# A change to a kernel

A Trainium2 kernel in raw Bass. Each change is traced through the code before it is run; then its result is given, and at the end why.

## The inputs

From the reference program:

~~~python
kernel_name = 'mk_conv_seq_d1_conv_nchw128_1a1f66'
_drawn_inputs = setup_inputs
def setup_inputs(seed: int = 0):
    np.random.seed(seed)
    _w = jnp.asarray
    def _rec_inputs():
        import jax
        import jax.numpy as jnp
        _gk = jax.random.key(seed)
        x = -0.0003957 + 1 * jax.random.normal(jax.random.fold_in(_gk, 1), (32, 128, 56, 56), jnp.float32)
        return x
    x = _rec_inputs()
    def _L0_conv_setup():
        import jax, jax.numpy as jnp
        import numpy as np
        POOL_K = 8
        THRESH = 0.05
        EPS = 1e-05
        def _round_ste(x):
            return x + jax.lax.stop_gradient(jnp.round(x) - x)
        def _quant_act_uint(x, scale, bits):
            n = 2.0 ** bits - 1.0
            return jnp.clip(_round_ste(x / scale), 0.0, n) * scale
        def _quant_weight_per_oc(w, bits):
            n = 2.0 ** (bits - 1) - 1.0
            s = jnp.max(jnp.abs(w), axis=(1, 2, 3), keepdims=True) / n
            return jnp.clip(_round_ste(w / s), -n, n) * s
        def _conv(x, w):
            return jax.lax.conv_general_dilated(x, w, window_strides=(1, 1), padding=((1, 1), (1, 1)), dimension_numbers=('NCHW', 'OIHW', 'NCHW'))
        def _predictor_mask(x):
            B, C, H, W = x.shape
            pooled = x.reshape(B, C, H // POOL_K, POOL_K, W // POOL_K, POOL_K).mean(axis=(3, 5))
            m = pooled >= THRESH
            m = jnp.repeat(jnp.repeat(m, POOL_K, axis=2), POOL_K, axis=3)
            return jax.lax.stop_gradient(m)
        key = jax.random.key(seed)
        k1, k2, k3 = jax.random.split(key, 3)
        x = jax.random.normal(k1, (32, 128, 56, 56), jnp.float32)
        w_high = jax.random.normal(k2, (128, 128, 3, 3), jnp.float32) * 0.05
        w_low = jax.random.normal(k3, (128, 128, 3, 3), jnp.float32) * 0.05
        return {'x': x, 'w_high': w_high, 'w_low': w_low, 'act_scale_high': jnp.float32(0.02), 'act_scale_low': jnp.float32(0.04)}
    _L0_conv_all = _L0_conv_setup()
    _L0_conv_in = {k: v for k, v in _L0_conv_all.items() if k in ('w_high', 'w_low', 'act_scale_high', 'act_scale_low', )}
    del _L0_conv_all
    return {
        "x": x,
        "L0_conv_w_high": _L0_conv_in["w_high"],
        "L0_conv_w_low": _L0_conv_in["w_low"],
        "L0_conv_act_scale_high": _L0_conv_in["act_scale_high"],
        "L0_conv_act_scale_low": _L0_conv_in["act_scale_low"],
    }
def setup_inputs(seed=0):
    import zlib
    import numpy as np
    out = dict(_drawn_inputs(seed))
    spreads = {}
    factors = {}
    for name, (base, spread) in spreads.items():
        noise = np.random.default_rng([zlib.crc32(name.encode()), seed]).standard_normal(out[name].shape)
        drawn = base * np.exp(spread * noise) if base else spread * noise
        out[name] = jnp.asarray(drawn.astype(out[name].dtype))
    for name, factor in factors.items():
        out[name] = (out[name] * factor).astype(out[name].dtype)
    return out
~~~

## The kernel

This version passes the check below. Parts that the changes do not touch are left out, as marked.

~~~python
from contextlib import ExitStack
import concourse.bass as bass
from concourse import mybir
ALU = mybir.AluOpType
ACT = mybir.ActivationFunctionType
AX = mybir.AxisListType
F32 = mybir.dt.float32
F16 = mybir.dt.float16
I16 = mybir.dt.int16
POOL = 8
THRESH = 0.05
# ... lines 12 to 18 stand in the diff
    assert C == P and OC == P and H == 56 and W == 56 and B % 2 == 0 and B >= 6
    BY, BX = H // POOL, W // POOL
    HW = H * W
# ... lines 22 to 39 stand in the diff
    xd = x.rearrange("b c h w -> b c (h w)")
    yd = y.rearrange("b c h w -> b c (h w)")
    with ExitStack() as ctx:
        def sb(name, shape, dt):
            return ctx.enter_context(nc.sbuf_tensor(name, shape, dt))
        def sem(name):
            return ctx.enter_context(nc.semaphore(name))
        psum = ctx.enter_context(nc.psum_tensor("psum", [P, 8, 512], F32))
        BANK = [{"A": 4 * s, "B": 4 * s + 1, "T": 4 * s + 2,
# ... lines 49 to 67 stand in the diff
        wraw = {k: sb(f"wraw_{k}", [P, TAPS, C], F32) for k in "hl"}
        wint = {k: sb(f"wint_{k}", [P, TAPS, C], I16) for k in "hl"}
        wq = {k: sb(f"wq_{k}", [P, MATS, C], F16) for k in "hl"}
        wT = {k: sb(f"wT_{k}", [P, MATS, OC], F16) for k in "hl"}
# ... lines 72 to 78 stand in the diff
        neg_q_eps = {k: sb(f"neg_q_eps_{k}", [P, 1], F32) for k in "hl"}
        w_max = {k: sb(f"w_max_{k}", [P, 1], F32) for k in "hl"}
        w_scale = {k: sb(f"w_scale_{k}", [P, 1], F32) for k in "hl"}
        w_inv = {k: sb(f"w_inv_{k}", [P, 1], F32) for k in "hl"}
        ones = sb("ones", [P, 1], F16)
        one = sb("one", [P, 1], F32)
        out_scale = {k: sb(f"out_scale_{k}", [P, 1], F32) for k in "hl"}
        inv_high = sb("inv_high", [P, 1], F32)
        ratio = sb("ratio", [P, 1], F32)
        eps_sum = {k: sb(f"eps_sum_{k}", [P, 1], F32) for k in "hl"}
        bias_part = {k: sb(f"bias_part_{k}", [P, 1], F32) for k in "hl"}
        bias = sb("bias", [P, 1], F32)
        s_scales = sem("scales_loaded")
        s_w = {k: sem(f"w_loaded_{k}") for k in "hl"}
        s_ident = sem("ident_ready")
        s_chain = {e: sem(f"setup_chain_{e}") for e in ("vector", "gpsimd")}
        s_w_inv = {k: sem(f"w_inv_ready_{k}") for k in "hl"}
        s_act = sem("act_scales_ready")
        s_border = [sem(f"borders_ready{p}") for p in range(2)]
        s_w_sum = {k: sem(f"w_sum_ready_{k}") for k in "hl"}
        s_eps_sum = {k: sem(f"eps_sum_ready_{k}") for k in "hl"}
        s_out_scales = sem("out_scales_ready")
        s_ratio = sem("ratio_ready")
        s_bias = sem("bias_ready")
        s_wq = {k: sem(f"wq_ready_{k}") for k in "hl"}
        s_wt = {k: sem(f"w_transposed_{k}") for k in "hl"}
        s_wT = {k: sem(f"wT_ready_{k}") for k in "hl"}
        s_x_start = sem("x_start_loaded")
        s_x = [sem(f"x_loaded{p}") for p in range(2)]
        s_pooled = sem("x_pooled")
        s_chosen = sem("blocks_chosen")
        s_mask = {k: sem(f"mask_ready_{k}") for k in "hl"}
        s_round = {k: sem(f"rounded_ready_{k}") for k in "hl"}
        s_clip = {k: sem(f"clipped_ready_{k}") for k in "hl"}
        s_plane = {k: sem(f"plane_ready_{k}") for k in "hl"}
        s_diff = {k: sem(f"differences_ready_{k}") for k in "hl"}
        s_upper = sem("upper_ready")
        s_lower = sem("lower_ready")
        s_neg = sem("neg_out_scale_ready")
# ... lines 118 to 124 stand in the diff
        s_stored = [sem(f"y_stored{p}") for p in range(2)]
        block = ctx.enter_context(nc.Block())
        def rows(buf, at, stride, count):
            flat = buf[:, :]
            return bass.AP(flat.tensor, flat.offset + at, [list(flat.ap[0]), [stride, count], [1, W]])
# ... lines 130 to 142 stand in the diff
            return band in FAST and not first_image(n)
# ... lines 144 to 156 stand in the diff
        def setup_link(eng, name):
            count = [0]
            def link(ins):
                count[0] += 1
                ins.then_inc(s_chain[name], 1)
                eng.wait_ge(s_chain[name], count[0])
            return link
# ... lines 164 to 169 stand in the diff
            sp.dma_start(xbuf[0][:, cut:HW], xd[0, :, cut:HW]).then_inc(s_x[0], 16)
            sp.dma_start(xbuf[1][:, :], xd[1, :, :]).then_inc(s_x[1], 16)
            def value(n, v):
# ... lines 173 to 204 stand in the diff
        def _(pool):
            nc.gpsimd.memset(zero[:, :], 0.0).then_inc(s_ident, 1)
            nc.gpsimd.memset(ones[:, :], 1.0).then_inc(s_ident, 1)
# ... lines 208 to 213 left out
            def borders(p):
                for k in "lh":
# ... lines 216 to 218 left out
                    for part in (top, sides, bottom):
# ... lines 220 to 222 left out
                        nc.gpsimd.tensor_scalar(part, src, neg_q_eps[k][:, 0:1], 1.0, ALU.add, ALU.mult
                                                ).then_inc(s_border[p], 1)
                    closing = rowsum[k][p][:, PAIRS * PITCH:PAIRS * PITCH + 2]
                    nc.gpsimd.tensor_scalar(closing, zero[:, :].to_broadcast(list(closing.shape)),
                                            neg_q_eps[k][:, 0:1], 2.0, ALU.add, ALU.mult).then_inc(s_border[p], 1)
            link = setup_link(pool, "gpsimd")
# ... lines 229 to 235 stand in the diff
            for k in "lh":
                pool.wait_ge(s_eps_sum[k], 1)
                link(nc.gpsimd.tensor_tensor(bias_part[k][:, :], eps_sum[k][:, :], out_scale[k][:, :], ALU.mult))
            nc.gpsimd.tensor_tensor(bias[:, :], bias_part["h"][:, :], bias_part["l"][:, :], ALU.add
                                    ).then_inc(s_bias, 1)
        @block.tensor
        def _(pe):
            pe.wait_ge(s_ident, 5)
            def turn_weights(k, m):
                t0, t1 = TURNS[m]
                bank = psum[:, TURN_BANKS[k][m], :].bitcast(F16)
                for t in range(t0, t1):
                    last = nc.tensor.transpose(bank[:, (t - t0) * OC:(t - t0 + 1) * OC], wq[k][:, t, :], ident[:, :])
                last.then_inc(s_wt[k], 1)
            def sum_weights(k):
                pe.wait_ge(s_wT[k], 2)
                for t in range(TAPS):
# ... lines 253 to 307 stand in the diff
            def body(i, p, _):
                n = 2 * i + p
                if early(n):
                    pe.wait_ge(s_border[p], BORDERS)
                for pair in range(BANDS // 2):
                    if first_image(n) and pair == 0:
                        pe.wait_ge(s_wT["l"], 2)
                        low(n, p, 0)
                        pe.wait_ge(s_wq["h"], 3)
                        turn_weights("h", 0)
# ... lines 318 to 329 stand in the diff
                        if k == "l":
                            pe.wait_ge(s_eps_sum["l"], 1)
                        else:
                            pe.wait_ge(s_wT["l"], 3)
# ... lines 334 to 364 stand in the diff
                bank = psum[:, TURN_BANKS[k][m], :].bitcast(F16)
                nc.scalar.copy(wT[k][:, t0:t1, :], bank[:, 0:(t1 - t0) * OC].rearrange("p (t o) -> p t o", o=OC)
                               ).then_inc(s_wT[k], 1)
            act.wait_ge(s_ident, 4)
            nc.scalar.activation(warm[:, :], zero[:, :], ACT.Relu)
# ... lines 370 to 439 stand in the diff
                    if k == "l":
                        link(last)
                    else:
                        last.then_inc(s_act, 1)
            def weights(k):
# ... lines 445 to 449 left out
                nc.vector.reciprocal(w_inv[k][:, :], w_scale[k][:, :]).then_inc(s_w_inv[k], 1)
# ... lines 451 to 456 left out
                for at, of in ((G21, 6), (G01, 0)):
                    nc.vector.tensor_tensor(wq[k][:, at:at + 3, :], wq[k][:, of:of + 3, :], wq[k][:, 3:6, :],
                                            ALU.subtract).then_inc(s_wq[k], 1)
            def fast_weights(k):
                dve.wait_ge(s_wq[k], 1)
                nc.vector.tensor_tensor(outer_taps[k][:, :, :], wq[k][:, 0:3, :], wq[k][:, 6:9, :], ALU.add
                                        ).then_inc(s_taps[k], 1)
                nc.vector.tensor_scalar(half_taps[k][:, :, :], wq[k][:, 3:6, :], 0.5, None, ALU.mult
                                        ).then_inc(s_taps[k], 1)
                dve.wait_ge(s_taps[k], 2)
                for at, op in ((GP, ALU.add), (GM, ALU.subtract)):
                    nc.vector.scalar_tensor_tensor(wq[k][:, at:at + 3, :], outer_taps[k][:, :, :], 0.5,
                                                   half_taps[k][:, :, :], ALU.mult, op).then_inc(s_wq[k], 1)
            def low_ratio():
                dve.wait_ge(s_out_scales, 2)
                link(nc.vector.reciprocal(inv_high[:, :], out_scale["h"][:, :]))
                nc.vector.tensor_tensor(ratio[:, :], out_scale["l"][:, :], inv_high[:, :], ALU.mult
# ... lines 474 to 630 stand in the diff
    import concourse.bacc as bacc
    from concourse.bass_utils import run_bass_kernel_spmd
# ... lines 633 to 644 stand in the diff
    y = nc.dram_tensor("y", (b, arrays["w_high"].shape[0], h, w), F32, kind="ExternalOutput").ap()
    conv_program(nc, *args, y)
    result = run_bass_kernel_spmd(nc, [arrays], core_ids=[0])
    return result.results[0]["y"]
~~~

## The check

Each version is built for the chip and then run in the instruction-level simulator with its race detector on. The run must end, and the outputs must be finite and agree with the reference within bounds. A version can fail by a data race, a semaphore race, a deadlock, NaN or inf, wrong values, a read of memory that it has not written, or a refusal by the build. The simulator fills memory that was never written with NaN and refuses most reads of bytes that still belong to an earlier tile.

## Change 1, to the kernel above

~~~diff
--- before.py
+++ after.py
@@ -12,7 +12,7 @@
 EPS = 1e-5
 TAPS = 9
 BITS = {"h": (8, 8), "l": (4, 4)}
-def conv_program(nc, x, w_high, w_low, scale_high, scale_low, y):
+def conv_program(nc, x, w_high, w_low, scales, y):
     B, C, H, W = x.shape
     OC = w_high.shape[0]
     P = 128
@@ -22,18 +22,17 @@
     PITCH = W + 2
     PLANE = (H + 2) * PITCH + 4
     PAIRS = H // 2
-    BANDS = 4
-    T_ROWS = PAIRS // BANDS
-    N = T_ROWS * W
-    assert N <= 512
+    BAND = ((0, 8), (8, 8), (16, 4), (20, 8))
+    BANDS = len(BAND)
+    N_MAX = 8 * W
+    assert N_MAX <= 512 and sum(count for _, count in BAND) == PAIRS
     SUMS = PAIRS * PITCH + 2
-    CUT = (0, 4, BY)
+    CUT = (0, 3, BY)
     PART = [(CUT[q], CUT[q + 1]) for q in range(2)]
     FAST = (3,)
     MATS = TAPS + 12
     G21, G01, GP, GM = TAPS, TAPS + 3, TAPS + 6, TAPS + 9
     FIRST_MATS = TAPS + 6
-    OUTER = 2 * T_ROWS * PITCH + 2
     INNER_PITCH = PITCH + 2
     BORDERS = 8
     TILES = 3
@@ -49,19 +48,19 @@
                  "M0": 4 * s, "M3": 4 * s + 1, "M1": 4 * s + 2, "M2": 4 * s + 3} for s in range(2)]
         xbuf = [sb(f"xbuf{p}", [P, HW], F32) for p in range(2)]
         ybuf = [sb(f"ybuf{p}", [P, HW], F32) for p in range(2)]
-        rounded = {k: sb(f"rounded_{k}", [P, HW], I16) for k in "hl"}
+        rounded = {k: [sb(f"rounded_{k}{p}", [P, HW], I16) for p in range(2)] for k in "hl"}
         clipped = {k: sb(f"clipped_{k}", [P, HW], F16) for k in "hl"}
         plane = {k: [sb(f"plane_{k}{p}", [P, PLANE], F16) for p in range(2)] for k in "hl"}
         rowsum = {k: [sb(f"rowsum_{k}{p}", [P, SUMS], F16) for p in range(2)] for k in "hl"}
-        outer = {k: {b: [sb(f"outer_{k}{b}{p}", [P, OUTER], F16) for p in range(2)] for b in FAST} for k in "hl"}
-        inner = {k: {b: [sb(f"inner_{k}{b}{p}", [P, T_ROWS * INNER_PITCH], F16) for p in range(2)] for b in FAST}
+        outer = {k: {b: [sb(f"outer_{k}{b}{p}", [P, 2 * BAND[b][1] * PITCH + 2], F16) for p in range(2)] for b in FAST} for k in "hl"}
+        inner = {k: {b: [sb(f"inner_{k}{b}{p}", [P, BAND[b][1] * INNER_PITCH], F16) for p in range(2)] for b in FAST}
                  for k in "hl"}
         pooled = sb("pooled", [P, BY * BX], F32)
         chosen = sb("chosen", [P, BY * BX], F16)
-        mask = {k: sb(f"mask_{k}", [P, BY, W], F16) for k in "hl"}
-        shared = [sb(f"shared{s}", [P, N], F32) for s in range(2)]
-        upper = sb("upper", [P, N], F32)
-        lower = sb("lower", [P, N], F32)
+        mask = {k: [sb(f"mask_{k}{p}", [P, BY, W], F16) for p in range(2)] for k in "hl"}
+        shared = [sb(f"shared{s}", [P, N_MAX], F32) for s in range(2)]
+        upper = sb("upper", [P, N_MAX], F32)
+        lower = sb("lower", [P, N_MAX], F32)
         outer_taps = {k: sb(f"outer_taps_{k}", [P, 3, C], F16) for k in "hl"}
         half_taps = {k: sb(f"half_taps_{k}", [P, 3, C], F16) for k in "hl"}
         neg_out_scale = sb("neg_out_scale", [P, 1], F32)
@@ -72,7 +71,8 @@
         ident = sb("ident", [P, P], F16)
         zero = sb("zero", [P, 1], F16)
         warm = sb("warm", [P, 1], F16)
-        act_scale = {k: sb(f"act_scale_{k}", [P, 1], F32) for k in "hl"}
+        act_scales_sb = sb("act_scales", [P, 2], F32)
+        act_scale = {k: act_scales_sb[:, j:j + 1] for j, k in enumerate("lh")}
         inv_act = {k: sb(f"inv_act_{k}", [P, 1], F32) for k in "hl"}
         eps_int = {k: sb(f"eps_int_{k}", [P, 1], I16) for k in "hl"}
         q_eps = {k: sb(f"q_eps_{k}", [P, 1], F32) for k in "hl"}
@@ -118,7 +118,9 @@
         s_taps = {k: sem(f"tap_sums_ready_{k}") for k in "hl"}
         s_rowsum = {k: sem(f"rowsum_ready_{k}") for k in "hl"}
         s_low = sem("low_product")
+        s_low_inner = sem("low_inner_products")
         s_scaled = sem("low_scaled")
+        s_scaled_inner = sem("low_inner_scaled")
         s_high = sem("high_product")
         s_shared = sem("shared_ready")
         s_out = sem("y_rows_ready")
@@ -130,13 +132,20 @@
         PRODUCTS = {"T": ((None, 3),), "A": ((0, 0), (2, G21)), "B": ((1, G01), (3, 6)),
                     "M1": ((None, GP),), "M2": (("d1-d2", GM),), "M0": (("d0-d2", 0),), "M3": (("d1-d3", 6),)}
         def moving(k, p, band, row, dx):
+            t0, count = BAND[band]
             if row == "d1-d2":
-                return rows(inner[k][band][p], 1 + dx, INNER_PITCH, T_ROWS)
+                return rows(inner[k][band][p], 1 + dx, INNER_PITCH, count)
             if row in ("d0-d2", "d1-d3"):
-                return rows(outer[k][band][p], (row == "d1-d3") * PITCH + 1 + dx, 2 * PITCH, T_ROWS)
+                return rows(outer[k][band][p], (row == "d1-d3") * PITCH + 1 + dx, 2 * PITCH, count)
             if row is None:
-                return rows(rowsum[k][p], band * T_ROWS * PITCH + 1 + dx, PITCH, T_ROWS)
-            return rows(plane[k][p], (2 * band * T_ROWS + row) * PITCH + 1 + dx, 2 * PITCH, T_ROWS)
+                return rows(rowsum[k][p], t0 * PITCH + 1 + dx, PITCH, count)
+            return rows(plane[k][p], (2 * t0 + row) * PITCH + 1 + dx, 2 * PITCH, count)
+        def columns(band):
+            return BAND[band][1] * W
+        def fast_index(n, band):
+            return len(FAST) * (n - 1) + FAST.index(band)
+        def prepared(n, q=1):
+            return n + 1 + q
         def first_image(n):
             return isinstance(n, int) and n == 0
         def fast(n, band):
@@ -144,13 +153,13 @@
         def early(n):
             return isinstance(n, int) and n < 2
         def over_images(eng, body):
-            body(0, 0, True)
-            body(0, 1, True)
+            body(0, 0, 2)
+            body(0, 1, 2)
             with eng.Fori(1, B // 2 - 1) as i:
-                body(i, 0, True)
-                body(i, 1, True)
-            body(B // 2 - 1, 0, True)
-            body(B // 2 - 1, 1, False)
+                body(i, 0, 2)
+                body(i, 1, 2)
+            body(B // 2 - 1, 0, 1)
+            body(B // 2 - 1, 1, 0)
         TURN_BANKS = {"l": (3, 7, 3), "h": (4, 5, 3)}
         TURNS = ((0, 8), (8, FIRST_MATS), (FIRST_MATS, MATS))
         w_sum = {"l": psum[:, 3, 0:1], "h": psum[:, 7, 0:1]}
@@ -164,6 +173,7 @@
         @block.sync
         def _(sp):
             cut = PART[0][1] * POOL * W
+            sp.dma_start(act_scales_sb[:, :], scales).then_inc(s_scales, 16)
             sp.dma_start(wraw["l"][:, :, :], w_low).then_inc(s_w["l"], 16)
             sp.dma_start(xbuf[0][:, 0:cut], xd[0, :, 0:cut]).then_inc(s_x_start, 16)
             sp.dma_start(wraw["h"][:, :, :], w_high).then_inc(s_w["h"], 16)
@@ -173,32 +183,34 @@
                 return v if isinstance(n, int) else sp.snap(v)
             def load_after(i, p):
                 n = 2 * i + p
-                sp.wait_ge(s_pooled, value(n, 2 * n + 2))
+                sp.wait_ge(s_pooled, value(n, prepared(n)))
                 sp.wait_ge(s_round["l"], value(n, 2 * n + 2))
                 sp.wait_ge(s_round["h"], value(n, 2 * n + 2))
                 sp.dma_start(xbuf[p][:, :], xd[bass.ds(2 * i + p + 2, 1), :, :].rearrange("b c n -> (b c) n")
                              ).then_inc(s_x[p], 16)
-            half = HW // 2
+            half = 2 * BAND[2][0] * W
+            PARTS = ((0, half), (half, HW))
             def store(i, p, part):
                 n = 2 * i + p
+                a, b = PARTS[part]
                 sp.wait_ge(s_out, 8 * n + 4 * part + 4)
-                sp.dma_start(yd[bass.ds(n, 1), :, part * half:(part + 1) * half].rearrange("b c n -> (b c) n"),
-                             ybuf[p][:, part * half:(part + 1) * half]).then_inc(s_stored[p], 16)
+                sp.dma_start(yd[bass.ds(n, 1), :, a:b].rearrange("b c n -> (b c) n"), ybuf[p][:, a:b]
+                             ).then_inc(s_stored[p], 16)
             load_after(0, 0)
+            load_after(0, 1)
             def step(i, p, load=True):
                 store(i, p, 0)
                 if load:
-                    load_after(i + p, 1 - p)
+                    load_after(i + 1, p)
                 store(i, p, 1)
             step(0, 0)
             step(0, 1)
             with sp.Fori(1, B // 2 - 2) as i:
                 step(i, 0)
                 step(i, 1)
-            step(B // 2 - 2, 0)
-            step(B // 2 - 2, 1, load=False)
-            step(B // 2 - 1, 0, load=False)
-            step(B // 2 - 1, 1, load=False)
+            for i in range(B // 2 - 2, B // 2):
+                step(i, 0, load=False)
+                step(i, 1, load=False)
             sp.wait_ge(s_stored[0], 32 * (B // 2))
             sp.wait_ge(s_stored[1], 32 * (B // 2))
         @block.gpsimd
@@ -229,7 +241,7 @@
             borders(0)
             for k in "lh":
                 pool.wait_ge(s_w_inv[k], 1)
-                nc.gpsimd.tensor_tensor(out_scale[k][:, :], w_scale[k][:, :], act_scale[k][:, :], ALU.mult
+                nc.gpsimd.tensor_tensor(out_scale[k][:, :], w_scale[k][:, :], act_scale[k], ALU.mult
                                         ).then_inc(s_out_scales, 1)
             borders(1)
             pool.wait_ge(s_out_scales, 2)
@@ -253,55 +265,59 @@
                     last = nc.tensor.matmul(w_sum[k], wT[k][:, t, :], ones[:, :], start=(t == 0), stop=(t == TAPS - 1))
                 last.then_inc(s_w_sum[k], 1)
             def products(k, p, band, tile):
-                out = psum[:, BANK[band % 2][tile], 0:N]
+                out = psum[:, BANK[band % 2][tile], 0:columns(band)]
                 parts = [(row, mat + dx, dx) for row, mat in PRODUCTS[tile] for dx in range(3)]
                 for j, (row, mat, dx) in enumerate(parts):
                     last = nc.tensor.matmul(out, wT[k][:, mat, :], moving(k, p, band, row, dx),
                                             start=(k == "l" and j == 0), stop=(j == len(parts) - 1),
                                             skip_group_check=True)
                 return last
+            def wait_prepared(signal, n, band):
+                if first_image(n):
+                    pe.wait_ge(signal, 1 if band == 0 else 2)
+                elif band == 0:
+                    pe.wait_ge(signal, prepared(n))
             def low(n, p, band):
                 g = BANDS * n + band
                 new = not (first_image(n) and band < 2)
+                wait_prepared(s_rowsum["l"], n, band)
+                if new:
+                    pe.wait_ge(s_shared, g - 1)
                 if fast(n, band):
                     if early(n):
                         pe.wait_ge(s_wT["l"], 3)
-                    pe.wait_ge(s_diff["l"], 2 * (len(FAST) * (n - 1) + FAST.index(band) + 1))
-                    pe.wait_ge(s_shared, g - 1)
+                    pe.wait_ge(s_diff["l"], 2 * fast_index(n, band) + 2)
                     products("l", p, band, "M1")
+                    products("l", p, band, "M2").then_inc(s_low_inner, 1)
                     pe.wait_ge(s_out, 2 * g - 3)
-                    products("l", p, band, "M2")
                     products("l", p, band, "M0")
                     pe.wait_ge(s_out, 2 * g - 2)
                     products("l", p, band, "M3").then_inc(s_low, 1)
-                    return
-                if band % 2 == 0:
-                    pe.wait_ge(s_rowsum["l"], 2 * n + band // 2 + 1)
-                if new:
-                    pe.wait_ge(s_shared, g - 1)
-                products("l", p, band, "T")
-                if new:
-                    pe.wait_ge(s_out, 2 * g - 3)
-                products("l", p, band, "A")
-                if new:
-                    pe.wait_ge(s_out, 2 * g - 2)
-                products("l", p, band, "B").then_inc(s_low, 1)
+                else:
+                    products("l", p, band, "T")
+                    if new:
+                        pe.wait_ge(s_out, 2 * g - 3)
+                    products("l", p, band, "A")
+                    if new:
+                        pe.wait_ge(s_out, 2 * g - 2)
+                    products("l", p, band, "B").then_inc(s_low, 1)
             def high(n, p, band):
                 g = BANDS * n + band
-                if band % 2 == 0:
-                    pe.wait_ge(s_rowsum["h"], 2 * n + band // 2 + 1)
-                pe.wait_ge(s_scaled, g + 1)
+                wait_prepared(s_rowsum["h"], n, band)
                 if fast(n, band):
                     if early(n):
                         pe.wait_ge(s_wT["h"], 3)
-                    pe.wait_ge(s_diff["h"], 2 * (len(FAST) * (n - 1) + FAST.index(band) + 1))
+                    pe.wait_ge(s_diff["h"], 2 * fast_index(n, band) + 2)
+                    pe.wait_ge(s_scaled_inner, fast_index(n, band) + 1)
                     products("h", p, band, "M1").then_inc(s_high, 1)
                     products("h", p, band, "M2")
+                    pe.wait_ge(s_scaled, g + 1)
                     products("h", p, band, "M0").then_inc(s_high, 1)
                     products("h", p, band, "M3").then_inc(s_high, 1)
-                    return
-                for tile in "TAB":
-                    products("h", p, band, tile).then_inc(s_high, 1)
+                else:
+                    pe.wait_ge(s_scaled, g + 1)
+                    for tile in "TAB":
+                        products("h", p, band, tile).then_inc(s_high, 1)
             pe.wait_ge(s_wq["l"], 3)
             turn_weights("l", 0)
             turn_weights("l", 1)
@@ -318,12 +334,14 @@
                         turn_weights("h", 1)
                         sum_weights("l")
                         sum_weights("h")
+                        high(n, p, 0)
                         low(n, p, 1)
+                        high(n, p, 1)
                     else:
                         low(n, p, 2 * pair)
                         low(n, p, 2 * pair + 1)
-                    high(n, p, 2 * pair)
-                    high(n, p, 2 * pair + 1)
+                        high(n, p, 2 * pair)
+                        high(n, p, 2 * pair + 1)
                     if first_image(n):
                         k = "lh"[pair]
                         pe.wait_ge(s_wq[k], 5)
@@ -334,31 +352,36 @@
                         turn_weights(k, 2)
             over_images(pe, body)
         def elements(q):
+            if q is None:
+                return slice(0, HW)
             return slice(PART[q][0] * POOL * W, PART[q][1] * POOL * W)
         @block.scalar
         def _(act):
-            for k, scale in (("l", scale_low), ("h", scale_high)):
-                act.dma_start(act_scale[k][:, :], scale.to_broadcast([P, 1])).then_inc(s_scales, 16)
             def quantise(k, i, p, q):
                 n = 2 * i + p
                 if first_image(n):
+                    part = elements(q)
                     if q == 0:
                         act.wait_ge(s_x_start, 16)
                     else:
                         act.wait_ge(s_x[p], 16)
                 else:
+                    part = slice(q * HW // 2, (q + 1) * HW // 2)
                     if q == 0:
                         act.wait_ge(s_x[p], 16 * i + 16)
-                    act.wait_ge(s_clip[k], 2 * n - 1 + q)
-                nc.scalar.activation(rounded[k][:, elements(q)], xbuf[p][:, elements(q)], ACT.Relu,
+                        if not early(n):
+                            act.wait_ge(s_clip[k], prepared(n - 2))
+                nc.scalar.activation(rounded[k][p][:, part], xbuf[p][:, part], ACT.Relu,
                                      scale=inv_act[k][:, 0:1]).then_inc(s_round[k], 1)
-            def masks(n, a0, a1):
+            def masks(n, p, q=None):
+                a0, a1 = (0, BY) if q is None else PART[q]
+                act.wait_ge(s_chosen, prepared(n, 1 if q is None else q))
                 for k, sign, offset in (("l", -1.0, one[:, 0:1]), ("h", 1.0, 0.0)):
-                    if not first_image(n):
-                        act.wait_ge(s_plane[k], 2 * n)
-                    nc.scalar.activation(mask[k][:, a0:a1, :].rearrange("p a (b x) -> p (a b) x", x=POOL),
+                    if not early(n):
+                        act.wait_ge(s_plane[k], prepared(n - 2))
+                    nc.scalar.activation(mask[k][p][:, a0:a1, :].rearrange("p a (b x) -> p (a b) x", x=POOL),
                                          chosen[:, a0 * BX:a1 * BX].unsqueeze(2).to_broadcast([P, (a1 - a0) * BX, POOL]),
-                                         ACT.Identity, scale=sign, bias=offset).then_inc(s_mask[k], a1 - a0)
+                                         ACT.Identity, scale=sign, bias=offset).then_inc(s_mask[k], 1)
             def turned_weights(k, m):
                 t0, t1 = TURNS[m]
                 act.wait_ge(s_wt[k], m + 1)
@@ -370,70 +393,92 @@
             act.wait_ge(s_act, 1)
             quantise("l", 0, 0, 0)
             quantise("h", 0, 0, 0)
-            act.wait_ge(s_chosen, 1)
-            masks(0, *PART[0])
-            for k in "lh":
-                turned_weights(k, 0)
-                turned_weights(k, 1)
+            masks(0, 0, 0)
+            for m in range(2):
+                turned_weights("l", m)
             quantise("l", 0, 0, 1)
             quantise("h", 0, 0, 1)
-            act.wait_ge(s_chosen, 2)
-            masks(0, *PART[1])
+            for m in range(2):
+                turned_weights("h", m)
+            def scale_banks(bank, count, band):
+                banks = psum[:, bank:bank + count, 0:columns(band)]
+                return nc.scalar.activation(banks, banks, ACT.Identity, scale=ratio[:, 0:1])
             def low_scaled(n, band):
                 g = BANDS * n + band
+                first = BANK[band % 2]["A"]
                 if first_image(n) and band == 0:
                     act.wait_ge(s_ratio, 1)
-                act.wait_ge(s_low, g + 1)
-                tiles = TILES + fast(n, band)
-                banks = psum[:, 4 * (band % 2):4 * (band % 2) + tiles, 0:N]
-                nc.scalar.activation(banks, banks, ACT.Identity, scale=ratio[:, 0:1]).then_inc(s_scaled, 1)
+                if fast(n, band):
+                    act.wait_ge(s_low_inner, fast_index(n, band) + 1)
+                    scale_banks(first + 2, 2, band).then_inc(s_scaled_inner, 1)
+                    act.wait_ge(s_low, g + 1)
+                    scale_banks(first, 2, band).then_inc(s_scaled, 1)
+                else:
+                    act.wait_ge(s_low, g + 1)
+                    scale_banks(first, 3, band).then_inc(s_scaled, 1)
             def shared_tile(n, band):
                 g = BANDS * n + band
                 if first_image(n) and band == 0:
                     act.wait_ge(s_bias, 1)
                 act.wait_ge(s_high, TILES * g + 1)
-                nc.scalar.activation(shared[band % 2][:, :], psum[:, BANK[band % 2]["T"], 0:N], ACT.Identity,
-                                     bias=bias[:, 0:1], scale=out_scale["h"][:, 0:1]).then_inc(s_shared, 1)
-            def body(i, p, after):
+                nc.scalar.activation(shared[band % 2][:, 0:columns(band)], psum[:, BANK[band % 2]["T"], 0:columns(band)],
+                                     ACT.Identity, bias=bias[:, 0:1], scale=out_scale["h"][:, 0:1]
+                                     ).then_inc(s_shared, 1)
+            def body(i, p, ahead):
                 n = 2 * i + p
-                ahead = (i + p, 1 - p)
-                if after:
-                    quantise("l", *ahead, 0)
-                low_scaled(n, 0)
                 if first_image(n):
+                    low_scaled(n, 0)
                     for k in "lh":
                         act.wait_ge(s_w_sum[k], 1)
                         nc.scalar.activation(eps_sum[k][:, :], w_sum[k], ACT.Identity, scale=q_eps[k][:, 0:1]
                                              ).then_inc(s_eps_sum[k], 1)
-                if after:
-                    quantise("l", *ahead, 1)
+                    masks(0, 0, 1)
+                    shared_tile(n, 0)
+                    quantise("l", 0, 1, 0)
+                    quantise("l", 0, 1, 1)
+                    low_scaled(n, 1)
+                    quantise("h", 0, 1, 0)
+                    shared_tile(n, 1)
+                    quantise("h", 0, 1, 1)
+                    turned_weights("l", 2)
+                    masks(1, 1)
+                    for q in range(2):
+                        quantise("l", 1, 0, q)
+                    low_scaled(n, 2)
+                    low_scaled(n, 3)
+                    shared_tile(n, 2)
+                    shared_tile(n, 3)
+                    for q in range(2):
+                        quantise("h", 1, 0, q)
+                    turned_weights("h", 2)
+                    return
+                if ahead > 0:
+                    masks(n + 1, 1 - p)
+                if ahead > 1:
+                    quantise("l", i + 1, p, 0)
+                low_scaled(n, 0)
+                if ahead > 1:
+                    quantise("l", i + 1, p, 1)
                 low_scaled(n, 1)
                 shared_tile(n, 0)
-                if after:
-                    quantise("h", *ahead, 0)
+                if ahead > 1:
+                    quantise("h", i + 1, p, 0)
                 shared_tile(n, 1)
-                if first_image(n):
-                    turned_weights("l", 2)
-                if after:
-                    quantise("h", *ahead, 1)
+                if ahead > 1:
+                    quantise("h", i + 1, p, 1)
                 low_scaled(n, 2)
-                if after:
-                    act.wait_ge(s_chosen, n + 3)
-                    masks(n + 1, 0, BY)
                 low_scaled(n, 3)
                 shared_tile(n, 2)
                 shared_tile(n, 3)
-                if first_image(n):
-                    turned_weights("h", 2)
             over_images(act, body)
         @block.vector
         def _(dve):
             link = setup_link(dve, "vector")
             def act_scales():
-                dve.wait_ge(s_scales, 32)
+                dve.wait_ge(s_scales, 16)
                 for k in "lh":
                     top = 2.0 ** BITS[k][0] - 1.0
-                    link(nc.vector.reciprocal(inv_act[k][:, :], act_scale[k][:, :]))
+                    link(nc.vector.reciprocal(inv_act[k][:, :], act_scale[k]))
                     link(nc.vector.tensor_scalar(eps_int[k][:, :], inv_act[k][:, :], EPS, 0.0, ALU.mult, ALU.max))
                     link(nc.vector.tensor_scalar(q_eps[k][:, :], eps_int[k][:, :], top, None, ALU.min))
                     last = nc.vector.tensor_scalar(neg_q_eps[k][:, :], q_eps[k][:, :], -1.0, None, ALU.mult)
@@ -474,157 +519,169 @@
                                         ).then_inc(s_ratio, 1)
                 nc.vector.tensor_scalar(neg_out_scale[:, :], out_scale["h"][:, :], -1.0, None, ALU.mult
                                         ).then_inc(s_neg, 1)
-            def pool_part(i, p, q):
+            def pool_blocks(i, p, q=None):
                 n = 2 * i + p
-                a0, a1 = PART[q]
+                a0, a1 = (0, BY) if q is None else PART[q]
                 if first_image(n) and q == 0:
                     dve.wait_ge(s_x_start, 16)
-                elif first_image(n) or q == 0:
+                else:
                     dve.wait_ge(s_x[p], 16 * i + 16)
                 nc.vector.tensor_reduce(
                     pooled[:, a0 * BX:a1 * BX].rearrange("p (a b) -> p a b", b=BX),
                     xbuf[p][:, elements(q)].rearrange("p (a y b x) -> p a b y x", y=POOL, b=BX, x=POOL),
                     AX.XY, ALU.add).then_inc(s_pooled, 1)
-            def choose(n, a0, a1, pooled_parts):
-                dve.wait_ge(s_pooled, pooled_parts)
+            def choose(n, q=None):
+                a0, a1 = (0, BY) if q is None else PART[q]
+                dve.wait_ge(s_pooled, prepared(n, 1 if q is None else q))
                 if not first_image(n):
                     for k in "hl":
-                        dve.wait_ge(s_mask[k], BY * n)
+                        dve.wait_ge(s_mask[k], prepared(n - 1))
                 nc.vector.tensor_scalar(chosen[:, a0 * BX:a1 * BX], pooled[:, a0 * BX:a1 * BX], 1.0 / POOL ** 2, THRESH,
                                         ALU.mult, ALU.is_ge).then_inc(s_chosen, 1)
-            def clip(k, n, q):
-                dve.wait_ge(s_round[k], 2 * n + q + 1)
-                nc.vector.tensor_scalar(clipped[k][:, elements(q)], rounded[k][:, elements(q)],
+            def clip(k, n, p, q=None):
+                dve.wait_ge(s_round[k], 2 * n + 2 if q is None else q + 1)
+                nc.vector.tensor_scalar(clipped[k][:, elements(q)], rounded[k][p][:, elements(q)],
                                         2.0 ** BITS[k][0] - 1.0, q_eps[k][:, 0:1], ALU.min, ALU.subtract
                                         ).then_inc(s_clip[k], 1)
-            def apply_mask(k, n, p, q):
-                a0, a1 = PART[q]
-                dve.wait_ge(s_clip[k], 2 * n + q + 1)
-                dve.wait_ge(s_mask[k], BY * n + (a1 if first_image(n) else BY))
+            def apply_mask(k, n, p, q=None):
+                a0, a1 = (0, BY) if q is None else PART[q]
+                dve.wait_ge(s_clip[k], prepared(n, 1 if q is None else q))
+                dve.wait_ge(s_mask[k], prepared(n, 1 if q is None else q))
                 if not early(n):
                     dve.wait_ge(s_high, TILES * BANDS * (n - 1))
                 nc.vector.tensor_tensor(
                     rows(plane[k][p], (a0 * POOL + 1) * PITCH + 2, PITCH, (a1 - a0) * POOL
                          ).rearrange("p (a y) w -> p a y w", y=POOL),
                     clipped[k][:, elements(q)].rearrange("p (a y w) -> p a y w", y=POOL, w=W),
-                    mask[k][:, a0:a1, :].unsqueeze(2).to_broadcast([P, a1 - a0, POOL, W]),
+                    mask[k][p][:, a0:a1, :].unsqueeze(2).to_broadcast([P, a1 - a0, POOL, W]),
                     ALU.mult).then_inc(s_plane[k], 1)
-            def row_sums(k, n, p, q):
-                t0, t1 = PART[q][0] * POOL // 2, PART[q][1] * POOL // 2
+            def row_sums(k, n, p, q=None):
+                a0, a1 = (0, BY) if q is None else PART[q]
+                t0, t1 = a0 * POOL // 2, a1 * POOL // 2
                 if early(n):
                     dve.wait_ge(s_border[p], BORDERS)
-                dve.wait_ge(s_plane[k], 2 * n + q + 1)
+                dve.wait_ge(s_plane[k], prepared(n, 1 if q is None else q))
                 flat = plane[k][p][:, :]
                 def source(r):
                     return bass.AP(flat.tensor, flat.offset + (2 * t0 + r) * PITCH,
                                    [list(flat.ap[0]), [2 * PITCH, t1 - t0], [1, PITCH]])
                 nc.vector.tensor_tensor(rowsum[k][p][:, t0 * PITCH:t1 * PITCH].rearrange("p (t w) -> p t w", w=PITCH),
                                         source(1), source(2), ALU.add).then_inc(s_rowsum[k], 1)
-            def differences(k, n, p):
+            def differences(k, n, p, band):
                 if early(n):
                     dve.wait_ge(s_border[p], BORDERS)
-                dve.wait_ge(s_plane[k], 2 * n + 2)
+                dve.wait_ge(s_plane[k], prepared(n))
                 flat = plane[k][p][:, :]
-                for band in FAST:
-                    r0 = 2 * band * T_ROWS
-                    at = r0 * PITCH
-                    nc.vector.tensor_tensor(outer[k][band][p][:, :], flat[:, at:at + OUTER],
-                                            flat[:, at + 2 * PITCH:at + 2 * PITCH + OUTER], ALU.subtract
-                                            ).then_inc(s_diff[k], 1)
-                    d1, d2 = (bass.AP(flat.tensor, flat.offset + (r0 + r) * PITCH,
-                                      [list(flat.ap[0]), [2 * PITCH, T_ROWS], [1, INNER_PITCH]]) for r in (1, 2))
-                    nc.vector.tensor_tensor(inner[k][band][p][:, :].rearrange("p (t w) -> p t w", w=INNER_PITCH),
-                                            d1, d2, ALU.subtract).then_inc(s_diff[k], 1)
+                t0, count = BAND[band]
+                at, size = 2 * t0 * PITCH, 2 * count * PITCH + 2
+                nc.vector.tensor_tensor(outer[k][band][p][:, :], flat[:, at:at + size],
+                                        flat[:, at + 2 * PITCH:at + 2 * PITCH + size], ALU.subtract
+                                        ).then_inc(s_diff[k], 1)
+                d1, d2 = (bass.AP(flat.tensor, flat.offset + (2 * t0 + r) * PITCH,
+                                  [list(flat.ap[0]), [2 * PITCH, count], [1, INNER_PITCH]]) for r in (1, 2))
+                nc.vector.tensor_tensor(inner[k][band][p][:, :].rearrange("p (t w) -> p t w", w=INNER_PITCH),
+                                        d1, d2, ALU.subtract).then_inc(s_diff[k], 1)
+            def y_rows(p, band, e):
+                t0, count = BAND[band]
+                return rows(ybuf[p], (2 * t0 + e) * W, 2 * W, count)
+            def tile(band, name):
+                return psum[:, BANK[band % 2][name], 0:columns(band)]
+            def by_rows(flat):
+                return flat.rearrange("p (t w) -> p t w", w=W)
             def fast_rows(n, p, band):
                 g = BANDS * n + band
-                f = len(FAST) * (n - 1) + FAST.index(band)
+                f = fast_index(n, band)
                 dve.wait_ge(s_shared, g + 1)
                 dve.wait_ge(s_high, TILES * g + 2)
-                m2 = psum[:, BANK[band % 2]["M2"], 0:N]
                 for to, scale, ready in ((upper, neg_out_scale, s_upper), (lower, out_scale["h"], s_lower)):
-                    nc.vector.scalar_tensor_tensor(to[:, :], m2, scale[:, 0:1], shared[band % 2][:, :],
-                                                   ALU.mult, ALU.add).then_inc(ready, 1)
-                for e, tile, scale, part, ready in ((0, "M0", out_scale["h"], upper, s_upper),
+                    nc.vector.scalar_tensor_tensor(to[:, 0:columns(band)], tile(band, "M2"), scale[:, 0:1],
+                                                   shared[band % 2][:, 0:columns(band)], ALU.mult, ALU.add
+                                                   ).then_inc(ready, 1)
+                for e, name, scale, part, ready in ((0, "M0", out_scale["h"], upper, s_upper),
                                                     (1, "M3", neg_out_scale, lower, s_lower)):
                     dve.wait_ge(s_high, TILES * g + 2 + e)
                     dve.wait_ge(ready, f + 1)
-                    nc.vector.scalar_tensor_tensor(
-                        rows(ybuf[p], (2 * T_ROWS * band + e) * W, 2 * W, T_ROWS),
-                        psum[:, BANK[band % 2][tile], 0:N].rearrange("p (t w) -> p t w", w=W), scale[:, 0:1],
-                        part[:, :].rearrange("p (t w) -> p t w", w=W), ALU.mult, ALU.add).then_inc(s_out, 1)
+                    nc.vector.scalar_tensor_tensor(y_rows(p, band, e), by_rows(tile(band, name)), scale[:, 0:1],
+                                                   by_rows(part[:, 0:columns(band)]), ALU.mult, ALU.add
+                                                   ).then_inc(s_out, 1)
             def out_row(n, p, band, e):
                 g = BANDS * n + band
                 if e == 0:
                     dve.wait_ge(s_shared, g + 1)
                 dve.wait_ge(s_high, TILES * g + 2 + e)
-                tile = psum[:, BANK[band % 2]["AB"[e]], 0:N].rearrange("p (t w) -> p t w", w=W)
-                nc.vector.scalar_tensor_tensor(
-                    rows(ybuf[p], (2 * T_ROWS * band + e) * W, 2 * W, T_ROWS), tile, out_scale["h"][:, 0:1],
-                    shared[band % 2][:, :].rearrange("p (t w) -> p t w", w=W), ALU.mult, ALU.add).then_inc(s_out, 1)
+                nc.vector.scalar_tensor_tensor(y_rows(p, band, e), by_rows(tile(band, "AB"[e])), out_scale["h"][:, 0:1],
+                                               by_rows(shared[band % 2][:, 0:columns(band)]), ALU.mult, ALU.add
+                                               ).then_inc(s_out, 1)
+            def out_rows(n, p, band):
+                if fast(n, band):
+                    fast_rows(n, p, band)
+                else:
+                    out_row(n, p, band, 0)
+                    out_row(n, p, band, 1)
             act_scales()
             weights("l")
-            pool_part(0, 0, 0)
-            choose(0, *PART[0], 1)
-            clip("l", 0, 0)
+            pool_blocks(0, 0, 0)
+            choose(0, 0)
+            clip("l", 0, 0, 0)
             apply_mask("l", 0, 0, 0)
             row_sums("l", 0, 0, 0)
             weights("h")
-            clip("h", 0, 0)
+            clip("h", 0, 0, 0)
             apply_mask("h", 0, 0, 0)
             row_sums("h", 0, 0, 0)
             low_ratio()
-            pool_part(0, 0, 1)
-            choose(0, *PART[1], 2)
+            pool_blocks(0, 0, 1)
+            choose(0, 1)
             for k in "lh":
-                clip(k, 0, 1)
+                clip(k, 0, 0, 1)
             for k in "lh":
                 apply_mask(k, 0, 0, 1)
-            for k in "lh":
                 row_sums(k, 0, 0, 1)
-            def body(i, p, after):
+            def body(i, p, ahead):
                 n = 2 * i + p
-                m, mi, mp = n + 1, i + p, 1 - p
-                if after:
-                    pool_part(mi, mp, 0)
-                    pool_part(mi, mp, 1)
-                    choose(m, 0, BY, 2 * m + 2)
-                    clip("l", m, 0)
-                    clip("l", m, 1)
+                m, mp = n + 1, 1 - p
+                if first_image(n):
+                    pool_blocks(0, 1)
+                    out_rows(n, p, 0)
+                    choose(1)
+                    clip("l", m, mp)
+                    clip("h", m, mp)
+                    out_rows(n, p, 1)
+                    for k in "lh":
+                        fast_weights(k)
+                    pool_blocks(1, 0)
+                    choose(2)
+                    apply_mask("l", m, mp)
+                    row_sums("l", m, mp)
+                    out_rows(n, p, 2)
+                    apply_mask("h", m, mp)
+                    row_sums("h", m, mp)
+                    out_rows(n, p, 3)
+                    for k in "lh":
+                        differences(k, m, mp, 3)
+                    return
+                if ahead > 0:
+                    clip("l", m, mp)
+                    clip("h", m, mp)
+                    apply_mask("l", m, mp)
+                    apply_mask("h", m, mp)
+                    row_sums("l", m, mp)
                 if not early(n):
                     dve.wait_ge(s_stored[p], 32 * i)
-                out_row(n, p, 0, 0)
-                out_row(n, p, 0, 1)
-                if after:
-                    clip("h", m, 0)
-                if first_image(n):
-                    for k in "lh":
-                        fast_weights(k)
+                out_rows(n, p, 0)
+                if ahead > 0:
+                    row_sums("h", m, mp)
                 out_row(n, p, 1, 0)
+                if ahead > 0:
+                    differences("l", m, mp, 3)
                 out_row(n, p, 1, 1)
-                if after:
-                    apply_mask("l", m, mp, 0)
-                    clip("h", m, 1)
-                    apply_mask("l", m, mp, 1)
-                    row_sums("l", m, mp, 0)
-                    apply_mask("h", m, mp, 0)
-                    row_sums("l", m, mp, 1)
-                    differences("l", m, mp)
-                out_row(n, p, 2, 0)
-                out_row(n, p, 2, 1)
-                if after:
-                    apply_mask("h", m, mp, 1)
-                if fast(n, 3):
-                    if after:
-                        row_sums("h", m, mp, 0)
-                    fast_rows(n, p, 3)
-                else:
-                    out_row(n, p, 3, 0)
-                    if after:
-                        row_sums("h", m, mp, 0)
-                    out_row(n, p, 3, 1)
-                if after:
-                    row_sums("h", m, mp, 1)
-                    differences("h", m, mp)
+                if ahead > 0:
+                    differences("h", m, mp, 3)
+                if ahead > 1:
+                    pool_blocks(i + 1, p)
+                    choose(n + 2)
+                out_rows(n, p, 2)
+                out_rows(n, p, 3)
             over_images(dve, body)
 def kernel(x, L0_conv_w_high, L0_conv_w_low, L0_conv_act_scale_high, L0_conv_act_scale_low):
     import numpy as np
@@ -633,12 +690,10 @@
     nc = bacc.Bacc("TRN2", target_bir_lowering=False, num_devices=1)
     arrays, args = {}, []
     for name, a in (("x", x), ("w_high", L0_conv_w_high), ("w_low", L0_conv_w_low),
-                    ("act_scale_high", L0_conv_act_scale_high), ("act_scale_low", L0_conv_act_scale_low)):
+                    ("scales", np.tile(np.stack([L0_conv_act_scale_low, L0_conv_act_scale_high]), (128, 1)))):
         if a.ndim == 4 and name != "x":
             a = np.transpose(a, (0, 2, 3, 1)).reshape(a.shape[0], TAPS, a.shape[1])
         a = np.ascontiguousarray(a)
-        if a.ndim < 2:
-            a = a.reshape(1, 1)
         arrays[name] = a
         args.append(nc.dram_tensor(name, a.shape, mybir.dt.from_np(a.dtype), kind="ExternalInput").ap())
     b, _, h, w = arrays["x"].shape
~~~

### Trace

**Step 1. Hunks in order.**
- Signature: `scales` replaces two scale arguments.
- `BAND` holds 8, 8, 4 and 8 row pairs; `CUT=(0,3,7)`.
- `rounded` and `mask` are doubled by image parity. `shared`, `upper`, `lower`, `outer` and `inner` are resized.
- `act_scale` becomes slices of one [P,2] buffer.
- New semaphores are `s_low_inner` and `s_scaled_inner`.
- `moving` takes `BAND` offsets; helpers `prepared` and `fast_index` appear; `ahead` is 2, 1 or 0.
- SP loads two images ahead, and stores split at row 32.
- GpSimd reads `act_scale[k]`.
- PE has new waits, M2 moves before the `s_out` wait, and image 0 is reordered.
- ACT quantises image n+2, masks n+1 and scales the fast band in two parts.
- DVE uses whole-image steps and a new body order.
- The host builds a (128,2) `scales`.

**Step 2. Space and operands.** The large buffers, in bytes per partition, are:
- `xbuf` 25088, `ybuf` 25088, `rounded` 25088, `clipped` 12544.
- `plane` 26944, `rowsum` 13008, `outer` 7440, `inner` 3840, `mask` 3136.
- `shared`, `upper` and `lower` 7168; tap sums 3072.
- `wraw` 9216, `wint` 4608, `wq` and `wT` 21504, `ident` 256.

The total is about 188000, far below 208 KiB. `np.tile(np.stack(...),(128,1))` is (128,2), low first, matching `enumerate("lh")`. One DMA gives 16 and DVE waits for 16. GpSimd reads the scales after `s_w_inv`, which DVE raises after that wait.

**Step 3. Bounds.** Does band 3 run off a buffer? With t0=20 and count=8, `at`=2320, and 2320+116+930=3366 is within 3368. Inner reads end at 2436+812+60=3308. The `d1-d3` read ends at index 58+3+812+55=928, below 930. The `inner` read ends at 478, below 480. Each matmul of `products` has 448 or 224 columns, inside one bank.

**Step 4. Image 0 split.** Part 0 is 3 blocks, rows 0..23, plane rows 1..24, row sums t=0..11. Band 0 reads plane rows up to row 18 column 0 and row sums up to t=8 column 0, so `1 if band == 0` suffices. Bands 1 to 3 wait for 2, which covers everything. Input cut 3*8*56 matches `elements(0)`.

**Step 5. Counts.** Pooling, choosing, clipping, masks, planes and row sums each give 2 for image 0 and 1 afterwards. The total after image n is n+2, equal to `prepared(n)`. `s_round` gives 2 per image, total 2n+2. `s_diff` gives 2 per image from image 1, so 2(n-1)+2 fits. `s_out` stays 8 per image. Store part 0 waits 8n+4, which is bands 0 and 1, rows 0..31; `half`=2*16*56 agrees.

**Step 6. Loads.** `load_after(0,0)` and `(0,1)` fetch images 2 and 3. `step(i,p)` fetches 2(i+1)+p+2=n+4. With B=32 the loop is i=1..13, so i=13 fetches 30 and 31, and the last two i fetch none. ACT and DVE touch image n+2 while `ahead > 1`, through i=14: images 30 and 31. Each load waits on pooling and both roundings of the buffer's former image.

**Step 7. Reused buffers.** Can `rounded[k][p]` be overwritten early? `act.wait_ge(s_clip[k], prepared(n - 2))` guards it; for image 2 the value is 2, both parts of image 0. `mask[k][p]` waits for `s_plane` of n-2. `chosen` is rewritten after `s_mask[k] >= prepared(n-1)` for both k. `plane[p]`, `rowsum[p]`, `outer` and `inner` are rewritten after `s_high >= 12(n-1)`, so all products up to n-2 have ended. `clipped` is rewritten after the row sums waited for `s_plane`.

**Step 8. `pooled` in image 0.** `choose(1)` reads it, then `pool_blocks(1, 0)` rewrites it on DVE. Is this a race? It is a write after a read on one engine. ScalarE and VectorE queues are strict FIFO, and the Trainium skill's VectorE page describes two cases. A next op normally waits for the pipe to empty, but one that is not held starts earlier. The hazard measured there is a read after a write. Here the choose step is 49 elements. Clips and `out_rows(1)`, whose waits need ACT and PE work, stand between. `s_high >= 6` in `out_rows(1)` does not formally cover the choose. Elapsed work plus in-order issue makes damage implausible, though detector strictness remains a small doubt. In later bodies `apply_mask` waits for a mask that ACT made after `s_chosen`, which closes it.

**Step 9. PSUM, M2 moved.** Band 3 uses banks 4 to 7. M2 enters bank 7 before `s_out >= 2g-3`. Has DVE read the former M2, of g-4? Low g-2 on PE already waited `s_out >= 2(g-2)-2 = 2g-6`, which is both outputs of g-4, each after its M2 read through `ready`. For g=7, bank 7 held `w_sum["h"]`; ACT read it before `s_shared` reached 6. M1 in bank 6 is guarded by `s_shared >= g-1`.

**Step 10. Two-part scaling.** M2's increment implies M1, since matmuls complete in order. ACT scales banks 6 and 7 while PE writes 4 and 5. High M1 and M2 wait `s_scaled_inner`; M0 and M3 wait `s_scaled`. DVE waits 3g+2, meaning high M0 and therefore M2. Low's first product has `start`, so high adds onto scaled data. `shared` is rewritten only after PE saw `s_out >= 2g-2`. These accesses are ordered.

**Step 11. Image 0 banks.** `low(n,p,1)` enters 4, 5 and 6. Banks 4 and 5 held turned high weights; `sum_weights("h")` waited `s_wT >= 2` for their reads. Bank 3 is reused after `s_eps_sum["l"]`, then `s_wT["l"] >= 3`.

**Step 12. Deadlock, image 0.**
- ACT: `low_scaled(0,0)` needs `s_ratio` and low 0, neither needing part 1. The sums then need only turned weights. `masks(0,0,1)` needs `choose(0,1)`, issued before DVE needs that mask. `shared_tile(0,0)` needs high 0, which PE now issues before low 1.
- Low 1 needs row sum 2, from that mask. Quantising h of image 1 follows high 1, which needs no DVE output. DVE then clips, runs `out_rows(1)` and makes the fast weights to `s_wq`=5, releasing turn 2.
- `masks(1,1)` needs `choose(1)`, already issued; `choose(2)` needs that mask. Image 2's load needs image 0 pooled and rounded. No cycle.

**Step 13. Deadlock, middle and last.** In body n, ACT's `masks(n+1)` needs `choose(n+1)` from DVE body n-1. DVE's clips need rounding from ACT body n-1. `s_stored[p] >= 32*i` needs step n-2, whose load needs pooling and rounding of image n, done in body n-2. In body 30, `ahead`=1 masks and prepares 31 without pooling. In body 31 nothing is prepared.

**Step 14. Weighing.** No certain fault is found. The riskiest new access is M2 into bank 7, closed by the earlier `pe.wait_ge(s_out, 2 * g - 2)` of band g-2. The residual doubt is the same-queue reuse of `pooled`. The forecast is that the version should pass.

Verdict before the run: it passes the check (chance of passing: 86 in 100).

### Result

The version passed the check. It also gave the right result on a Trainium2 chip.

## Why change 1 passed

A near version deadlocked:

~~~text
DeadlockException: Deadlock detected!
simulate(): machine quiescent with 59 timeline(s) still parked — deadlock:
  core 0 I-1211: parked on SemWait { wait: SyncWait { sync_type: semaphore, id: 108, ant_name: Some("act_scales_ready"), wait_mode: sem_ge_imm, wait_value: Some(1), wait_reg: None }, receive_overhead_ns: 4 }
  core 0 I-1492: parked on SemWait { wait: SyncWait { sync_type: semaphore, id: 100, ant_name: Some("scales_loaded"), wait_mode: sem_ge_imm, wait_value: Some(32), wait_reg: None }, receive_overhead_ns: 7 }
[cut]
~~~

From that version to this one:

~~~diff
--- before.py
+++ after.py
@@ -476,5 +476,5 @@
             link = setup_link(dve, "vector")
             def act_scales():
-                dve.wait_ge(s_scales, 32)
+                dve.wait_ge(s_scales, 16)
                 for k in "lh":
                     top = 2.0 ** BITS[k][0] - 1.0
~~~

The change loads both activation scales with one transfer: `sp.dma_start(act_scales_sb[:, :], scales).then_inc(s_scales, 16)`. Before, ACT issued two transfers of 16 each, and DVE waited for 32. The two ACT transfers are removed, so `s_scales` can now only reach 16. The line that keeps this right is `dve.wait_ge(s_scales, 16)` in `act_scales`.

The near version differs in that line alone: it still waits for 32. Its message shows this directly: I-1492 is parked on `scales_loaded` with `wait_value: Some(32)`. `act_scales()` comes first in the DVE stream, so the last `neg_q_eps` write, which raises `s_act`, never happens. I-1211, parked on `act_scales_ready` at 1, matches ACT's `act.wait_ge(s_act, 1)`. The rest of the 59 parked timelines likely follow, since the weights, pooling and quantising all lie behind these two waits.

The deciding rule is that a wait must not ask for more than all the increments the program issues. The counts come from the code and the parked wait from the message. The Trainium skill adds that a DMA's data has all landed only at the full 16, so 16 is also no smaller than needed.

The near version was not run on a chip. Its count cannot be reached there either.

The trace in hindsight. The forecast was right. Step 2 decided it: "One DMA gives 16 and DVE waits for 16." Steps 12 and 13 closed the other possible cycles.

Step 12 is false in "follows high 1, which needs no DVE output". `high` for band 1 of image 0 waits for `s_rowsum["h"]` to reach 2, and DVE produces that. DVE issues it before its body begins, so the absence of a cycle still stands.

The doubt in step 8 about reuse of `pooled` was not flagged by the detector, and the chip gave the right result; that run alone does not prove an order. The step also passed over `dve.wait_ge(s_taps[k], 2)`, which stands between the two accesses. Step 12's count of `s_wq`=5 rests partly on left-out lines: the printed lines show four of the five increments.

To carry over. When a change merges or removes DMAs that share a semaphore, add up the increments that remain and compare the sum with every wait on that semaphore, including waits on other engines.
